# A change to a kernel

A Trainium2 kernel in Tile for eight cores. Each change is traced through the code before it is run; then its result is given, and at the end why.

## The inputs

From the reference program:

~~~python
kernel_name = 'mk_vit_tower_d1_tok_img256_r4_248e32'
~~~

The reference program's inputs, by name, type and shape, before any split over the cores:

~~~text
x: bfloat16 [32, 64, 64, 64]
L0_tok_ln_q_w: bfloat16 [64]
L0_tok_ln_q_b: bfloat16 [64]
L0_tok_Wq: bfloat16 [64, 64]
L0_tok_ln_kv_w: bfloat16 [64]
L0_tok_ln_kv_b: bfloat16 [64]
L0_tok_Wkv: bfloat16 [128, 64]
L0_tok_proj_w: bfloat16 [64, 64]
L0_tok_proj_b: bfloat16 [64]
L0_attn_Wx: bfloat16 [64, 128]
L0_attn_bx: bfloat16 [128]
L0_attn_Wbc: bfloat16 [64, 256]
L0_attn_bbc: bfloat16 [256]
L0_attn_Wd: bfloat16 [64, 128]
L0_attn_bd: bfloat16 [128]
L0_attn_Wy: bfloat16 [128, 64]
L0_attn_by: bfloat16 [64]
L0_ffn_w1s: bfloat16 [255, 64]
L0_ffn_b1s: bfloat16 [255]
L0_ffn_w2s: bfloat16 [255, 64, 64]
L0_ffn_b2s: bfloat16 [255, 64]
~~~

## The kernel

This version passes the check below.

~~~python
import numpy as np
import ml_dtypes
import concourse.bass as bass
from concourse import mybir
BF = mybir.dt.bfloat16
F32 = mybir.dt.float32
ALU = mybir.AluOpType
ACTF = mybir.ActivationFunctionType
AX = mybir.AxisListType
EPS = 1e-5
def input_shard_spec():
    return {"x": (("core_a", "core_b", "hbm"), None, None, None)}
def _consts():
    c = {}
    p = np.arange(128)
    c["ident"] = np.eye(128)
    big = np.zeros((128, 240))
    for img in range(2):
        for h in range(8):
            big[64 * img:64 * img + 64, 112 + 8 * img + h] = 1.0 / 64
    c["bigst"] = big
    big2 = np.zeros((128, 240))
    for i in range(128):
        big2[i, 112 + 8 * (i // 64) + (i % 64) // 8] = 1.0
    c["bighs"] = big2
    for par in range(2):
        m = np.zeros((128, 128))
        for r in range(128):
            j, img, h = r // 16, (r % 16) // 8, r % 8
            if j % 2 == par:
                m[r, 64 * img + 8 * h:64 * img + 8 * h + 8] = 1.0
        c["sel%d" % par] = m
    c["blk64"] = np.kron(np.eye(2), np.ones((64, 64))) / 64
    c["id16"] = np.eye(128) / 16
    c["ones"] = np.ones((128, 128))
    names, off, arrs = {}, 0, []
    for k, v in c.items():
        names[k] = (off, v.shape[1])
        off += v.shape[1]
        arrs.append(v)
    return names, np.concatenate(arrs, 1).astype(ml_dtypes.bfloat16)
def compute(tc, ins, mine):
    nc = tc.nc
    V, S, G, T = nc.vector, nc.scalar, nc.gpsimd, nc.tensor
    names, carr = _consts()
    cd = nc.inline_tensor(carr, name="kconsts")
    I = lambda k: ins[k]
    with tc.tile_pool(name="keep", bufs=1) as kp, tc.tile_pool(name="wk", bufs=2) as wp, \
            tc.tile_pool(name="ps", bufs=8, space=bass.MemoryType.PSUM) as pp:
        def psum(shape, dt=F32):
            return pp.tile(shape, dt, name="bank")
        def bank():
            return pp.tile([128, 512], F32, name="bank")
        S.preload_act_table_set("natural_log_exp_and_others")
        CT = kp.tile([128, carr.shape[1]], BF, name="CT")
        nc.scalar.dma_start(out=CT[:], in_=cd[:, :])
        C = lambda k: CT[:, names[k][0]:names[k][0] + names[k][1]]
        X = []
        for pr in range(2):
            t = kp.tile([128, 4096], BF, name="X%d" % pr)
            src = I("x")[2 * pr:2 * pr + 2].rearrange("i c h w -> (i c) (h w)")
            for q in range(4):
                nc.sync.dma_start(out=t[:, 1024 * q:1024 * q + 1024], in_=src[:, 1024 * q:1024 * q + 1024])
            X.append(t)
        def bcload(key, n):
            t = kp.tile([128, n], BF, name="bc_" + key)
            nc.gpsimd.dma_start(out=t[:], in_=I(key)[:].partition_broadcast(128))
            return t
        lnkw, lnkb = bcload("L0_tok_ln_kv_w", 64), bcload("L0_tok_ln_kv_b", 64)
        lnqw, lnqb = bcload("L0_tok_ln_q_w", 64), bcload("L0_tok_ln_q_b", 64)
        def nat2(src, name):
            t = kp.tile([128, 64], BF, name=name)
            nc.scalar.dma_start(out=t[0:64, :], in_=src)
            nc.scalar.dma_start(out=t[64:128, :], in_=src)
            return t
        kvw = I("L0_tok_Wkv")
        Wk = nat2(kvw[0:64, :], "Wk")
        Wv = nat2(kvw[64:128, :], "Wv")
        Wq = nat2(I("L0_tok_Wq")[:, :], "Wq")
        Pw = nat2(I("L0_tok_proj_w")[:, :], "Pw")
        def bdT(nat, name):
            b = kp.tile([128, 128], BF, name=name + "_n")
            V.memset(b[:], 0.0)
            V.tensor_copy(b[0:64, 0:64], nat[0:64, :])
            V.tensor_copy(b[64:128, 64:128], nat[64:128, :])
            ps = pp.tile([128, 128], BF, name="bank")
            T.transpose(ps[:], b[:], C("ident"))
            o = kp.tile([128, 128], BF, name=name)
            V.tensor_copy(o[:], ps[:])
            return o
        def lnfold(nat, w, b, scale, name):
            t = kp.tile([128, 64], F32, name=name + "_f")
            V.tensor_tensor(t[:], nat[:], w[:], ALU.mult)
            s = kp.tile([128, 1], F32, name=name + "_s")
            V.tensor_reduce(s[:], t[:], AX.X, ALU.add)
            V.tensor_scalar(s[:], s[:], 1.0 / 64, None, ALU.mult)
            cb = kp.tile([128, 64], BF, name=name + "_c")
            V.tensor_scalar(cb[:], t[:], s[:, 0:1], scale, ALU.subtract, ALU.mult)
            bias = None
            if b is not None:
                tb = kp.tile([128, 64], F32, name=name + "_tb")
                V.tensor_tensor(tb[:], nat[:], b[:], ALU.mult)
                bias = kp.tile([128, 1], F32, name=name + "_bi")
                V.tensor_reduce(bias[:], tb[:], AX.X, ALU.add)
                if scale != 1.0:
                    V.tensor_scalar(bias[:], bias[:], scale, None, ALU.mult)
            return bdT(cb, name), bias
        WkT, _ = lnfold(Wk, lnkw, None, 1.0, "WkT")
        WvT, vb = lnfold(Wv, lnkw, lnkb, 1.0, "WvT")
        WqT, qc = lnfold(Wq, lnqw, lnqb, 0.125, "WqT")
        PT = bdT(Pw, "PT")
        vbb = kp.tile([128, 1], BF, name="vbb")
        V.tensor_copy(vbb[:], vb[:])
        pbc = kp.tile([128, 1], BF, name="pbc")
        for i in range(2):
            nc.gpsimd.dma_start(out=pbc[64 * i:64 * i + 64, :], in_=I("L0_tok_proj_b")[:].rearrange("(p o) -> p o", o=1))
        c1p = psum([128, 1])
        T.matmul(c1p[:], PT[:], vbb[:], start=True, stop=True)
        c1 = kp.tile([128, 1], F32, name="c1")
        V.tensor_tensor(c1[:], c1p[:], pbc[:], ALU.add)
        WX = kp.tile([128, 4, 128], BF, name="WX")
        for i in range(2):
            sl = slice(64 * i, 64 * i + 64)
            nc.scalar.dma_start(out=WX[sl, 0, :], in_=I("L0_attn_Wx")[:, :])
            nc.scalar.dma_start(out=WX[sl, 1:3, :], in_=I("L0_attn_Wbc")[:, :].rearrange("c (k n) -> c k n", k=2))
            nc.scalar.dma_start(out=WX[sl, 3, :], in_=I("L0_attn_Wd")[:, :])
        bcolb = kp.tile([128, 4], BF, name="bcolb")
        nc.gpsimd.dma_start(out=bcolb[:, 0:1], in_=I("L0_attn_bx")[:].rearrange("(p o) -> p o", o=1))
        nc.gpsimd.dma_start(out=bcolb[:, 1:2], in_=I("L0_attn_bbc")[0:128].rearrange("(p o) -> p o", o=1))
        nc.gpsimd.dma_start(out=bcolb[:, 2:3], in_=I("L0_attn_bbc")[128:256].rearrange("(p o) -> p o", o=1))
        nc.gpsimd.dma_start(out=bcolb[:, 3:4], in_=I("L0_attn_bd")[:].rearrange("(p o) -> p o", o=1))
        bcol = kp.tile([128, 4], F32, name="bcol")
        V.tensor_copy(bcol[:], bcolb[:])
        Wy = kp.tile([128, 64], BF, name="Wy")
        nc.scalar.dma_start(out=Wy[:], in_=I("L0_attn_Wy")[:, :])
        rows = kp.tile([1, 320], BF, name="rows")
        V.memset(rows[:], 0.0)
        nc.gpsimd.dma_start(out=rows[:, 0:64], in_=I("L0_attn_by")[:].rearrange("(o n) -> o n", o=1))
        nc.gpsimd.dma_start(out=rows[:, 64:319], in_=I("L0_ffn_b1s")[:].rearrange("(o n) -> o n", o=1))
        ones1 = C("ones")[0:1, 0:128]
        w1n = kp.tile([128, 2, 128], BF, name="w1n")
        V.memset(w1n[:], 0.0)
        for i in range(2):
            nc.scalar.dma_start(out=w1n[:, 0, 64 * i:64 * i + 64], in_=I("L0_ffn_w1s")[0:128, :])
            nc.scalar.dma_start(out=w1n[0:127, 1, 64 * i:64 * i + 64], in_=I("L0_ffn_w1s")[128:255, :])
        w1T = kp.tile([128, 256], BF, name="w1T")
        for hf in range(2):
            ps = pp.tile([128, 128], BF, name="bank")
            T.transpose(ps[:], w1n[:, hf, :], C("ident"))
            V.tensor_copy(w1T[:, 128 * hf:128 * hf + 128], ps[:])
        W2 = kp.tile([64, 256, 64], BF, name="W2")
        V.memset(W2[:, 255:256, :], 0.0)
        w2v = I("L0_ffn_w2s").rearrange("n d o -> d n o")
        for q in range(5):
            nc.gpsimd.dma_start(out=W2[:, 51 * q:51 * q + 51, :], in_=w2v[:, 51 * q:51 * q + 51, :])
        b2 = kp.tile([128, 2, 64], BF, name="b2")
        V.memset(b2[:], 0.0)
        nc.scalar.dma_start(out=b2[:, 0, :], in_=I("L0_ffn_b2s")[0:128, :])
        nc.scalar.dma_start(out=b2[0:127, 1, :], in_=I("L0_ffn_b2s")[128:255, :])
        h2 = kp.tile([128, 8, 64], F32, name="h2")
        identf = kp.tile([128, 128], F32, name="identf")
        V.tensor_copy(identf[:], C("ident"))
        for pr in range(2):
            Xp = X[pr]
            Xv = Xp[:].rearrange("p (a s w t) -> p a s w t", a=16, s=4, w=16, t=4)
            red = psum([128, 256])
            for n in range(16):
                T.matmul(red[:], C("id16"), Xv[:, :, n // 4, :, n % 4], start=(n == 0), stop=(n == 15))
            redf = wp.tile([128, 256], F32, name="redf")
            S.copy(redf[:], red[:])
            redb = wp.tile([128, 2, 256], BF, name="redb")
            V.tensor_copy(redb[:, 0, :], redf[:])
            V.tensor_tensor(redb[:, 1, :], redf[:], redf[:], ALU.mult)
            st = psum([128, 2, 256])
            T.matmul(st[:], C("blk64"), redb[:], start=True, stop=True)
            def rstd_of(mean, ex2, n, nm):
                m2 = wp.tile([128, n], F32, name="m2" + nm)
                S.square(m2[:], mean)
                var = wp.tile([128, n], F32, name="var" + nm)
                V.tensor_tensor(var[:], ex2, m2[:], ALU.subtract)
                r = wp.tile([128, n], F32, name="r" + nm)
                V.tensor_scalar(var[:], var[:], 0.0, EPS, ALU.max, ALU.add)
                S.activation(var[:], var[:], ACTF.Ln)
                S.activation(r[:], var[:], ACTF.Exp, scale=-0.5)
                return r
            rq = rstd_of(st[:, 0, :], st[:, 1, :], 256, "q")
            qp = psum([128, 256])
            T.matmul(qp[:], WqT[:], redb[:, 0, :], start=True, stop=True)
            qt = wp.tile([128, 256], F32, name="qt")
            V.tensor_tensor(qt[:], qp[:], rq[:], ALU.mult)
            qe = wp.tile([128, 256, 4], BF, name="qe")
            V.tensor_scalar(qe[:], qt[:].unsqueeze(2).to_broadcast([128, 256, 4]), qc[:, 0:1], None, ALU.add)
            qev = qe[:].rearrange("p (a w) t -> p a (w t)", a=16)
            Xsq = wp.tile([128, 4096], BF, name="Xsq")
            for q in range(4):
                sl = slice(1024 * q, 1024 * q + 1024)
                G.tensor_tensor(Xsq[:, sl], Xp[:, sl], Xp[:, sl], ALU.mult)
            mean = bank()
            ex2 = bank()
            for j in range(8):
                lh = C("bigst")[:, 112 - 16 * j:240 - 16 * j]
                T.matmul(mean[:], lh, Xp[:, 512 * j:512 * j + 512], start=(j == 0), stop=(j == 7))
            for j in range(8):
                lh = C("bigst")[:, 112 - 16 * j:240 - 16 * j]
                T.matmul(ex2[:], lh, Xsq[:, 512 * j:512 * j + 512], start=(j == 0), stop=(j == 7))
            rk = rstd_of(mean[:], ex2[:], 512, "k")
            lg = bank()
            for j in range(8):
                kps = bank()
                T.matmul(kps[:], WkT[:], Xp[:, 512 * j:512 * j + 512], start=True, stop=True)
                kb = wp.tile([128, 512], BF, name="kb")
                S.copy(kb[:], kps[:])
                prod = wp.tile([128, 512], BF, name="prod")
                V.tensor_tensor(prod[:].rearrange("p (a s f) -> p a s f", a=2, s=4),
                                kb[:].rearrange("p (a s f) -> p a s f", a=2, s=4),
                                qev[:, 2 * j:2 * j + 2].unsqueeze(2).to_broadcast([128, 2, 4, 64]), ALU.mult)
                T.matmul(lg[:], C("bighs")[:, 112 - 16 * j:240 - 16 * j], prod[:], start=(j == 0), stop=(j == 7))
            L = wp.tile([128, 512], F32, name="L")
            V.tensor_tensor(L[:], lg[:], rk[:], ALU.mult)
            vw = lambda t: t[:].rearrange("p (a s w t) -> p a w s t", a=2, s=4, w=16, t=4)
            mx = wp.tile([128, 32], F32, name="mx")
            V.tensor_reduce(mx[:].rearrange("p (a w) -> p a w", a=2), vw(L), AX.XY, ALU.max)
            def bcst(t, a):
                return t[:].rearrange("p (a w) -> p a w", a=2)[:, a].unsqueeze(1).unsqueeze(3).to_broadcast([128, 4, 16, 4])
            L2 = wp.tile([128, 512], F32, name="L2")
            nw = lambda t, a: t[:].rearrange("p (a s w t) -> p a s w t", a=2, s=4, w=16, t=4)[:, a]
            for a in range(2):
                V.tensor_tensor(nw(L2, a), nw(L, a), bcst(mx, a), ALU.subtract)
            e = wp.tile([128, 512], F32, name="e")
            S.activation(e[:], L2[:], ACTF.Exp)
            sm = wp.tile([128, 32], F32, name="sm")
            V.tensor_reduce(sm[:].rearrange("p (a w) -> p a w", a=2), vw(e), AX.XY, ALU.add)
            rs = wp.tile([128, 32], F32, name="rs")
            V.reciprocal(rs[:], sm[:])
            er = wp.tile([128, 512], F32, name="er")
            V.tensor_tensor(er[:], e[:], rk[:], ALU.mult)
            at = wp.tile([128, 512], BF, name="at")
            for a in range(2):
                V.tensor_tensor(nw(at, a), nw(er, a), bcst(rs, a), ALU.mult)
            av = wp.tile([128, 4096], BF, name="av")
            for j in range(8):
                vps = bank()
                T.matmul(vps[:], WvT[:], Xp[:, 512 * j:512 * j + 512], start=True, stop=True)
                vbf = wp.tile([128, 512], BF, name="vbf")
                S.copy(vbf[:], vps[:])
                aps = bank()
                g = slice(32 * (j // 2), 32 * (j // 2) + 32)
                T.matmul(aps[:], C("sel%d" % (j % 2))[g, :], at[g, :], start=True, stop=True, tile_position=(32 * (j // 2), 0))
                V.tensor_tensor(av[:, 512 * j:512 * j + 512], aps[:], vbf[:], ALU.mult)
            h1p = psum([128, 256])
            avv = av[:].rearrange("p (a s w t) -> p a s w t", a=16, s=4, w=16, t=4)
            for n in range(16):
                T.matmul(h1p[:], PT[:], avv[:, :, n // 4, :, n % 4], start=(n == 0), stop=(n == 15))
            h1 = wp.tile([128, 256], F32, name="h1")
            V.scalar_tensor_tensor(h1[:], h1p[:], c1[:, 0:1], redf[:], ALU.add, ALU.add)
            hb = wp.tile([128, 2, 256], BF, name="hb")
            V.tensor_copy(hb[:, 0, :], h1[:])
            S.square(hb[:, 1, :], h1[:])
            st2 = psum([128, 2, 256])
            T.matmul(st2[:], C("blk64"), hb[:], start=True, stop=True)
            rh = rstd_of(st2[:, 0, :], st2[:, 1, :], 256, "q")
            xc = wp.tile([128, 256], F32, name="xc")
            V.tensor_tensor(xc[:], h1[:], st2[:, 0, :], ALU.subtract)
            xl = wp.tile([128, 256], BF, name="xl")
            V.tensor_tensor(xl[:], xc[:], rh[:], ALU.mult)
            yb = wp.tile([128, 2, 256], BF, name="yb")
            for i in range(2):
                sl = slice(64 * i, 64 * i + 64)
                p1 = psum([128, 2, 256])
                p2 = psum([128, 2, 256])
                for k in range(4):
                    T.matmul((p1 if k < 2 else p2)[:, k % 2, :], WX[sl, k, :], xl[sl, :], start=True, stop=True, tile_position=(64 * i, 0))
                th = wp.tile([128, 256], F32, name="th")
                S.activation(th[:], p2[:, 1, :], ACTF.Exp, bias=bcol[:, 3:4])
                V.tensor_scalar(th[:], th[:], 1.0, None, ALU.add)
                A = wp.tile([128, 256], F32, name="A")
                V.reciprocal(A[:], th[:])
                A1 = wp.tile([128, 256], F32, name="A1")
                V.tensor_scalar(A1[:], A[:], -1.0, 1.0, ALU.mult, ALU.add)
                u0 = wp.tile([128, 256], F32, name="u0")
                V.scalar_tensor_tensor(u0[:], p1[:, 1, :], bcol[:, 1:2], A1[:], ALU.add, ALU.mult)
                u = wp.tile([128, 256], F32, name="u")
                V.scalar_tensor_tensor(u[:], p1[:, 0, :], bcol[:, 0:1], u0[:], ALU.add, ALU.mult)
                hs = wp.tile([128, 256], F32, name="hs")
                V.tensor_tensor_scan(hs[:], A[:], u[:], 0.0, ALU.mult, ALU.add)
                V.scalar_tensor_tensor(yb[:, i, :], p2[:, 0, :], bcol[:, 2:3], hs[:], ALU.add, ALU.mult)
            for tt in range(2):
                tp = psum([128, 128])
                T.transpose(tp[:], h1[:, 128 * tt:128 * tt + 128], identf[:])
                hT = wp.tile([128, 128], F32, name="hT")
                S.copy(hT[:], tp[:])
                for i in range(2):
                    yp = psum([128, 64])
                    T.matmul(yp[:], yb[:, i, 128 * tt:128 * tt + 128], Wy[:], start=True, stop=False)
                    T.matmul(yp[:], ones1, rows[:, 0:64], start=False, stop=True)
                    V.tensor_tensor(h2[:, 4 * pr + 2 * i + tt, :], yp[:], hT[:, 64 * i:64 * i + 64], ALU.add)
        sq = kp.tile([128, 8, 64], F32, name="sq")
        V.tensor_tensor(sq[:], h2[:], h2[:], ALU.mult)
        s1 = kp.tile([128, 8], F32, name="s1")
        s2 = kp.tile([128, 8], F32, name="s2")
        V.tensor_reduce(s1[:], h2[:], AX.X, ALU.add)
        V.tensor_scalar(s1[:], s1[:], 1.0 / 64, None, ALU.mult)
        xn = kp.tile([128, 8, 64], F32, name="xn")
        V.tensor_tensor(xn[:], h2[:], s1[:].unsqueeze(2).to_broadcast([128, 8, 64]), ALU.subtract)
        V.tensor_tensor(sq[:], xn[:], xn[:], ALU.mult)
        V.tensor_reduce(s2[:], sq[:], AX.X, ALU.add)
        V.tensor_scalar(s2[:], s2[:], 1.0 / 64, EPS, ALU.mult, ALU.add)
        S.activation(s2[:], s2[:], ACTF.Ln)
        S.activation(s2[:], s2[:], ACTF.Exp, scale=-0.5)
        V.tensor_tensor(xn[:], xn[:], s2[:].unsqueeze(2).to_broadcast([128, 8, 64]), ALU.mult)
        HL = kp.tile([128, 8, 2, 64], BF, name="HL")
        V.tensor_copy(HL[:, :, 0, :], xn[:])
        V.tensor_tensor(HL[:, :, 1, :], xn[:], HL[:, :, 0, :], ALU.subtract)
        xT = kp.tile([128, 8, 128], BF, name="xT")
        for t in range(8):
            ps = pp.tile([128, 128], BF, name="bank")
            T.transpose(ps[:], HL[:, t].rearrange("p a b -> p (a b)"), C("ident"))
            S.copy(xT[:, t, :], ps[:])
        R = kp.tile([128, 8, 256], BF, name="R")
        M = kp.tile([128, 8, 256], F32, name="M")
        V.memset(R[:, :, 0:1], 1.0)
        V.memset(R[:, :, 255:256], 0.0)
        V.memset(M[:, :, 255:256], 0.0)
        B1 = kp.tile([128, 8, 256], BF, name="B1")
        sc = []
        for t in range(8):
            if t % 2 == 0:
                sc.append(psum([128, 2, 256]))
            o = sc[-1][:, t % 2, 0:255]
            T.matmul(o, xT[:, t, :], w1T[:, 0:255], start=True, stop=False)
            T.matmul(o, ones1, rows[:, 64:319], start=False, stop=True)
        for t2 in range(4):
            V.tensor_scalar(B1[:, 2 * t2:2 * t2 + 2, 0:255], sc[t2][:, :, 0:255], 0.0, None, ALU.is_gt)
        for lv in range(7):
            a, b = 2 ** lv - 1, 2 ** (lv + 1) - 1
            ch = R[:, :, 2 * a + 1:2 * b + 1].rearrange("p t (n c) -> p t n c", c=2)
            V.tensor_tensor(ch[:, :, :, 1], R[:, :, a:b], B1[:, :, a:b], ALU.mult)
            V.tensor_tensor(ch[:, :, :, 0], R[:, :, a:b], ch[:, :, :, 1], ALU.subtract)
        for t2 in range(4):
            V.tensor_tensor(M[:, 2 * t2:2 * t2 + 2, 0:255], sc[t2][:, :, 0:255], R[:, 2 * t2:2 * t2 + 2, 0:255], ALU.mult)
        Gm = kp.tile([128, 8, 256], BF, name="Gm")
        S.activation(M[:], M[:], ACTF.Abs)
        S.activation(Gm[:], M[:], ACTF.Gelu)
        fin = mine[:].rearrange("p (t c) -> p t c", t=8)
        for t in range(8):
            acc = psum([128, 64])
            for hf in range(2):
                ps = pp.tile([128, 128], BF, name="bank")
                T.transpose(ps[:], Gm[:, t, 128 * hf:128 * hf + 128], C("ident"))
                gT = wp.tile([128, 128], BF, name="gT")
                S.copy(gT[:], ps[:])
                T.matmul(acc[:], gT[:], b2[:, hf, :], start=(hf == 0), stop=False)
            for n8 in range(32):
                Y = psum([128, 8, 64])
                T.matmul(Y[:], xT[0:64, t, :], W2[:, 8 * n8:8 * n8 + 8, :], start=True, stop=True)
                Yg = wp.tile([128, 8, 64], BF, name="Yg")
                V.tensor_tensor(Yg[:], Y[:], Gm[:, t, 8 * n8:8 * n8 + 8].unsqueeze(2).to_broadcast([128, 8, 64]), ALU.mult)
                for n in range(8):
                    T.matmul(acc[:], C("ident"), Yg[:, n, :], start=False, stop=(n8 == 31 and n == 7))
            V.tensor_tensor(fin[:, t, :], acc[:], h2[:, t, :], ALU.add)
        return None
def kernel(tc, ins, outs):
    nc = tc.nc
    out = outs[0]
    with tc.tile_pool(name="fo", bufs=1) as fp:
        mine = fp.tile([128, 512], BF, name="mine")
        every = fp.tile([128, 8, 512], BF, name="every")
        compute_into(tc, ins, mine)
        with tc.collective(replica_groups=[list(range(8))], shared_outs=[every[:]], sems=1) as cc:
            (recv,) = cc.sems
            cc.remote_dma_broadcast_einops(every[:], mine[:], remote_sem=recv, repeat="R p f -> S p R f")
            cc.wait_inc(recv, 16, acquire=[every[:]])
        ov = out.rearrange("(r b) (tt p) c -> p r b tt c", r=8, tt=2)
        ev = every[:].rearrange("p r (b tt c) -> p r b tt c", b=4, tt=2)
        for r in range(8):
            for b in range(4):
                (nc.sync if r % 2 else nc.scalar).dma_start(out=ov[:, r, b], in_=ev[:, r, b])
def compute_into(tc, ins, mine):
    compute(tc, ins, mine)
~~~

## The check

Each version is built for the chip and then run in the instruction-level simulator with its race detector on. The run must end, and the outputs must be finite and agree with the reference within bounds. A version can fail by a data race, a semaphore race, a deadlock, NaN or inf, wrong values, a read of memory that it has not written, or a refusal by the build. The simulator fills memory that was never written with NaN and refuses most reads of bytes that still belong to an earlier tile. Tile gives a tile its slot at its first write; tiles of one tag take their slots in the order in which the code first writes them, while other ready work may be reordered; a deadlock over slots is found when the kernel is built.

## Change 1, to the kernel above

~~~diff
--- before.py
+++ after.py
@@ -33,19 +33,46 @@
     c["blk64"] = np.kron(np.eye(2), np.ones((64, 64))) / 64
     c["id16"] = np.eye(128) / 16
     c["ones"] = np.ones((128, 128))
+    wl = np.zeros((128, 128))
+    anc = np.zeros((128, 128))
+    need = np.zeros((128, 1))
+    lev = np.zeros((128, 2, 12))
+    for l in range(128):
+        n = 127 + l
+        lev[l, 1, 8 + l % 4] = 1
+        while n > 0:
+            par = (n - 1) // 2
+            right = n == 2 * par + 2
+            wl[par, l] = 1.0 if right else -1.0
+            need[l] += right
+            anc[l, par] = 1.0
+            n = par
+    for n in range(127):
+        d = int(np.log2(n + 1))
+        lev[n, 0, d if d < 6 else 6 + (n - 63) % 2] = 1
+    c["wl"] = wl
+    c["anc"] = anc
+    c["need"] = need
+    c["lev"] = lev.reshape(128, 24)
+    ex = np.zeros((128, 6, 128))
+    for k in range(6):
+        ex[64 + 2 * k, k, 0:64] = 1
+        ex[65 + 2 * k, k, 64:128] = 1
+    c["ex"] = ex.reshape(128, 768)
+    c["pad"] = np.zeros((128, 1))
     names, off, arrs = {}, 0, []
     for k, v in c.items():
         names[k] = (off, v.shape[1])
         off += v.shape[1]
         arrs.append(v)
     return names, np.concatenate(arrs, 1).astype(ml_dtypes.bfloat16)
-def compute(tc, ins, mine):
+def compute(tc, ins, kp):
     nc = tc.nc
     V, S, G, T = nc.vector, nc.scalar, nc.gpsimd, nc.tensor
     names, carr = _consts()
     cd = nc.inline_tensor(carr, name="kconsts")
     I = lambda k: ins[k]
-    with tc.tile_pool(name="keep", bufs=1) as kp, tc.tile_pool(name="wk", bufs=2) as wp, \
+    with tc.tile_pool(name="wk", bufs=2) as wp, \
             tc.tile_pool(name="ps", bufs=8, space=bass.MemoryType.PSUM) as pp:
         def psum(shape, dt=F32):
             return pp.tile(shape, dt, name="bank")
@@ -138,25 +165,73 @@
         nc.gpsimd.dma_start(out=rows[:, 0:64], in_=I("L0_attn_by")[:].rearrange("(o n) -> o n", o=1))
         nc.gpsimd.dma_start(out=rows[:, 64:319], in_=I("L0_ffn_b1s")[:].rearrange("(o n) -> o n", o=1))
         ones1 = C("ones")[0:1, 0:128]
+        F16 = mybir.dt.float16
+        ki = np.arange(128)
+        c16 = np.zeros((128, 128 + 32 + 128 + 1 + 1024))
+        c16[:, 0:128] = ki[:, None] < ki[None, :]
+        c16[:, 128:160] = ki[:, None] < 4 * np.arange(32)[None, :]
+        c16[:, 160:288] = 1.0
+        c16[:, 288] = ki
+        c16[:, 289:] = np.arange(1024)[None, :]
+        c16d = nc.inline_tensor(c16.astype(np.float16), name="kc16")
+        C16 = kp.tile([128, c16.shape[1]], F16, name="C16")
+        nc.scalar.dma_start(out=C16[:], in_=c16d[:, :])
+        iota = C16[:, 289:289 + 1024]
+        ones16 = C16[:, 160:288]
+        need = kp.tile([128, 1], F32, name="need")
+        V.tensor_copy(need[:], C("need"))
+        pk = kp.tile([128, 8], F32, name="pk")
+        for k in range(8):
+            V.tensor_scalar(pk[:, k:k + 1], C16[:, 288:289], 128.0 * k, None, ALU.add)
         w1n = kp.tile([128, 2, 128], BF, name="w1n")
         V.memset(w1n[:], 0.0)
+        b1c = kp.tile([128, 2], BF, name="b1c")
+        V.memset(b1c[:], 0.0)
+        b1v = I("L0_ffn_b1s")[:].rearrange("(p o) -> p o", o=1)
+        nc.gpsimd.dma_start(out=b1c[0:127, 0:1], in_=b1v[0:127, :])
+        nc.gpsimd.dma_start(out=b1c[:, 1:2], in_=b1v[127:255, :])
+        b1f = kp.tile([128, 2], F32, name="b1f")
+        V.tensor_copy(b1f[:], b1c[:])
         for i in range(2):
-            nc.scalar.dma_start(out=w1n[:, 0, 64 * i:64 * i + 64], in_=I("L0_ffn_w1s")[0:128, :])
-            nc.scalar.dma_start(out=w1n[0:127, 1, 64 * i:64 * i + 64], in_=I("L0_ffn_w1s")[128:255, :])
+            nc.scalar.dma_start(out=w1n[0:127, 0, 64 * i:64 * i + 64], in_=I("L0_ffn_w1s")[0:127, :])
+            nc.scalar.dma_start(out=w1n[:, 1, 64 * i:64 * i + 64], in_=I("L0_ffn_w1s")[127:255, :])
         w1T = kp.tile([128, 256], BF, name="w1T")
         for hf in range(2):
             ps = pp.tile([128, 128], BF, name="bank")
             T.transpose(ps[:], w1n[:, hf, :], C("ident"))
             V.tensor_copy(w1T[:, 128 * hf:128 * hf + 128], ps[:])
-        W2 = kp.tile([64, 256, 64], BF, name="W2")
-        V.memset(W2[:, 255:256, :], 0.0)
+        LB = kp.tile([128, 2, 76], BF, name="LB")
+        V.memset(LB[:, :, 12:76], 0.0)
+        V.tensor_copy(LB[:, :, 0:12], C("lev").rearrange("p (a b) -> p a b", a=2))
+        nc.scalar.dma_start(out=LB[0:127, 0, 12:76], in_=I("L0_ffn_b2s")[0:127, :])
+        nc.scalar.dma_start(out=LB[:, 1, 12:76], in_=I("L0_ffn_b2s")[127:255, :])
+        W2 = kp.tile([128, 32, 6, 64], BF, name="W2")
         w2v = I("L0_ffn_w2s").rearrange("n d o -> d n o")
-        for q in range(5):
-            nc.gpsimd.dma_start(out=W2[:, 51 * q:51 * q + 51, :], in_=w2v[:, 51 * q:51 * q + 51, :])
-        b2 = kp.tile([128, 2, 64], BF, name="b2")
-        V.memset(b2[:], 0.0)
-        nc.scalar.dma_start(out=b2[:, 0, :], in_=I("L0_ffn_b2s")[0:128, :])
-        nc.scalar.dma_start(out=b2[0:127, 1, :], in_=I("L0_ffn_b2s")[128:255, :])
+        Wt = kp.tile([128, 10, 64], BF, name="Wt")
+        def wload(dst, lo, hi, step=1, dup=1):
+            src = w2v[:, lo:hi:step, :]
+            if dup > 1:
+                for q in range(dup):
+                    nc.sync.dma_start(out=dst[:, q::dup, :], in_=src)
+            else:
+                nc.sync.dma_start(out=dst, in_=src)
+        for h_, o_ in ((0, 0), (1, 1)):
+            sl = slice(64 * h_, 64 * h_ + 64)
+            if h_ == 0:
+                wload(Wt[sl, 0:2, :], 0, 1, 1, 2)
+                wload(Wt[sl, 2:10, :], 3, 7, 1, 2)
+                wload(W2[sl, :, 2, :], 15, 31, 1, 2)
+            else:
+                wload(Wt[sl, 0:2, :], 1, 3)
+                wload(Wt[sl, 2:10, :], 7, 15)
+                wload(W2[sl, :, 2, :], 31, 63)
+            wload(W2[sl, :, 3, :], 63 + h_, 127, 2)
+            wload(W2[sl, :, 4, :], 127 + h_, 255, 4)
+            wload(W2[sl, :, 5, :], 129 + h_, 255, 4)
+        G.tensor_copy(W2[:, :, 0, :].rearrange("p (a b) o -> p a b o", a=2), Wt[:, 0:2, :].unsqueeze(2).to_broadcast([128, 2, 16, 64]))
+        G.tensor_copy(W2[:, :, 1, :].rearrange("p (a b) o -> p a b o", a=8), Wt[:, 2:10, :].unsqueeze(2).to_broadcast([128, 8, 4, 64]))
+        Z = kp.tile([128, 6, 1280], BF, name="Z")
+        G.memset(Z[:, :, 1024:1280], 0.0)
         h2 = kp.tile([128, 8, 64], F32, name="h2")
         identf = kp.tile([128, 128], F32, name="identf")
         V.tensor_copy(identf[:], C("ident"))
@@ -311,54 +386,149 @@
         HL = kp.tile([128, 8, 2, 64], BF, name="HL")
         V.tensor_copy(HL[:, :, 0, :], xn[:])
         V.tensor_tensor(HL[:, :, 1, :], xn[:], HL[:, :, 0, :], ALU.subtract)
-        xT = kp.tile([128, 8, 128], BF, name="xT")
+        xT = kp.tile([128, 1024], BF, name="xT")
+        ps = pp.tile([128, 1024], BF, name="bank")
         for t in range(8):
-            ps = pp.tile([128, 128], BF, name="bank")
-            T.transpose(ps[:], HL[:, t].rearrange("p a b -> p (a b)"), C("ident"))
-            S.copy(xT[:, t, :], ps[:])
-        R = kp.tile([128, 8, 256], BF, name="R")
-        M = kp.tile([128, 8, 256], F32, name="M")
-        V.memset(R[:, :, 0:1], 1.0)
-        V.memset(R[:, :, 255:256], 0.0)
-        V.memset(M[:, :, 255:256], 0.0)
-        B1 = kp.tile([128, 8, 256], BF, name="B1")
-        sc = []
+            T.transpose(ps[:, 128 * t:128 * t + 128], HL[:, t].rearrange("p a b -> p (a b)"), C("ident"))
+        S.copy(xT[:, 0:512], ps[:, 0:512])
+        V.tensor_copy(xT[:, 512:1024], ps[:, 512:1024])
+        XG = kp.tile([128, 8, 76], BF, name="XG")
+        G.tensor_copy(XG[:, :, 0:64], HL[:, :, 0, :])
+        Bt = kp.tile([128, 1024], BF, name="Bt")
+        GA = kp.tile([128, 2, 1024], BF, name="GA")
+        AB = kp.tile([128, 2, 1024], BF, name="AB")
+        hs_ = lambda q: slice(512 * q, 512 * q + 512)
+        for hf in range(2):
+            for q in range(2):
+                sp = bank()
+                T.matmul(sp[:], w1T[:, 128 * hf:128 * hf + 128], xT[:, hs_(q)], start=True, stop=True)
+                if hf == 0:
+                    V.tensor_scalar(Bt[:, hs_(q)], sp[:], b1f[:, 0:1], 0.0, ALU.add, ALU.is_gt)
+                S.activation(AB[:, hf, hs_(q)], sp[:], ACTF.Abs, bias=b1f[:, hf:hf + 1])
+        OH = kp.tile([128, 1024], F16, name="OH")
+        for q in range(2):
+            cp = bank()
+            T.matmul(cp[:], C("wl"), Bt[:, hs_(q)], start=True, stop=True)
+            V.tensor_scalar(OH[:, hs_(q)], cp[:], need[:, 0:1], None, ALU.is_equal)
+        CS = kp.tile([128, 1024], F16, name="CS")
+        V.tensor_tensor_scan(CS[:], OH[:], OH[:], 0.0, ALU.add, ALU.bypass)
+        for hf in range(2):
+            S.activation(GA[:, hf, :], AB[:, hf, :], ACTF.Gelu)
+        offp = psum([128, 1])
+        T.matmul(offp[:], C16[:, 0:128], CS[:, 1023:1024], start=True, stop=True)
+        stp = psum([1, 32])
+        T.matmul(stp[:], CS[:, 1023:1024], C16[:, 128:160], start=True, stop=True)
+        offm = kp.tile([128, 1], F32, name="offm")
+        V.tensor_scalar(offm[:], offp[:], -1.0, None, ALU.add)
+        MS = kp.tile([128, 1024], F16, name="MS")
+        V.scalar_tensor_tensor(MS[:], CS[:], offm[:, 0:1], OH[:], ALU.add, ALU.mult)
+        slp = psum([128, 8])
         for t in range(8):
-            if t % 2 == 0:
-                sc.append(psum([128, 2, 256]))
-            o = sc[-1][:, t % 2, 0:255]
-            T.matmul(o, xT[:, t, :], w1T[:, 0:255], start=True, stop=False)
-            T.matmul(o, ones1, rows[:, 64:319], start=False, stop=True)
-        for t2 in range(4):
-            V.tensor_scalar(B1[:, 2 * t2:2 * t2 + 2, 0:255], sc[t2][:, :, 0:255], 0.0, None, ALU.is_gt)
-        for lv in range(7):
-            a, b = 2 ** lv - 1, 2 ** (lv + 1) - 1
-            ch = R[:, :, 2 * a + 1:2 * b + 1].rearrange("p t (n c) -> p t n c", c=2)
-            V.tensor_tensor(ch[:, :, :, 1], R[:, :, a:b], B1[:, :, a:b], ALU.mult)
-            V.tensor_tensor(ch[:, :, :, 0], R[:, :, a:b], ch[:, :, :, 1], ALU.subtract)
-        for t2 in range(4):
-            V.tensor_tensor(M[:, 2 * t2:2 * t2 + 2, 0:255], sc[t2][:, :, 0:255], R[:, 2 * t2:2 * t2 + 2, 0:255], ALU.mult)
-        Gm = kp.tile([128, 8, 256], BF, name="Gm")
-        S.activation(M[:], M[:], ACTF.Abs)
-        S.activation(Gm[:], M[:], ACTF.Gelu)
-        fin = mine[:].rearrange("p (t c) -> p t c", t=8)
+            T.matmul(slp[:, t:t + 1], MS[:, 128 * t:128 * t + 128], ones16[:, 0:1], start=True, stop=True)
+        slot = kp.tile([128, 8], F32, name="slot")
+        V.tensor_copy(slot[:], slp[:])
+        PT_ = kp.tile([128, 8, 1024], BF, name="PT_")
         for t in range(8):
-            acc = psum([128, 64])
-            for hf in range(2):
-                ps = pp.tile([128, 128], BF, name="bank")
-                T.transpose(ps[:], Gm[:, t, 128 * hf:128 * hf + 128], C("ident"))
-                gT = wp.tile([128, 128], BF, name="gT")
-                S.copy(gT[:], ps[:])
-                T.matmul(acc[:], gT[:], b2[:, hf, :], start=(hf == 0), stop=False)
-            for n8 in range(32):
-                Y = psum([128, 8, 64])
-                T.matmul(Y[:], xT[0:64, t, :], W2[:, 8 * n8:8 * n8 + 8, :], start=True, stop=True)
-                Yg = wp.tile([128, 8, 64], BF, name="Yg")
-                V.tensor_tensor(Yg[:], Y[:], Gm[:, t, 8 * n8:8 * n8 + 8].unsqueeze(2).to_broadcast([128, 8, 64]), ALU.mult)
-                for n in range(8):
-                    T.matmul(acc[:], C("ident"), Yg[:, n, :], start=False, stop=(n8 == 31 and n == 7))
-            V.tensor_tensor(fin[:, t, :], acc[:], h2[:, t, :], ALU.add)
-        return None
+            V.tensor_scalar(PT_[:, t, :], iota, slot[:, t:t + 1], None, ALU.is_equal)
+        GM = kp.tile([128, 2, 1024], BF, name="GM")
+        V.tensor_tensor(GM[:, 1, :], GA[:, 1, :], OH[:], ALU.mult)
+        OHb = kp.tile([128, 1024], BF, name="OHb")
+        G.tensor_copy(OHb[:], OH[:])
+        for q in range(2):
+            rp = bank()
+            T.matmul(rp[:], C("anc"), OHb[:, hs_(q)], start=True, stop=True)
+            V.tensor_tensor(GM[:, 0, hs_(q)], rp[:], GA[:, 0, hs_(q)], ALU.mult)
+        h2b = kp.tile([128, 8, 64], F32, name="h2b")
+        for t4 in range(2):
+            gp = psum([128, 4, 76])
+            for t in range(4):
+                tt = 4 * t4 + t
+                for hf in range(2):
+                    T.matmul(gp[:, t, :], GM[:, hf, 128 * tt:128 * tt + 128], LB[:, hf, :], start=(hf == 0), stop=(hf == 1))
+            S.copy(XG[:, 4 * t4:4 * t4 + 4, 64:76], gp[:, :, 0:12])
+            V.tensor_tensor(h2b[:, 4 * t4:4 * t4 + 4, :], gp[:, :, 12:76], h2[:, 4 * t4:4 * t4 + 4, :], ALU.add)
+        I32 = mybir.dt.int32
+        sf = kp.tile([1, 32], F32, name="sf")
+        V.tensor_copy(sf[:], stp[:])
+        kf = kp.tile([1, 32], F32, name="kf")
+        V.tensor_scalar(kf[:], sf[:], 256.0, None, ALU.is_ge)
+        V.scalar_tensor_tensor(kf[:], sf[:], 512.0, kf[:], ALU.is_ge, ALU.add)
+        V.scalar_tensor_tensor(kf[:], sf[:], 768.0, kf[:], ALU.is_ge, ALU.add)
+        iv = kp.tile([1, 8, 2, 4], I32, name="iv")
+        s84 = lambda t: t[:].rearrange("o (a b) -> o a b", b=4)
+        V.tensor_copy(iv[:, :, 0, :], s84(sf))
+        V.scalar_tensor_tensor(iv[:, :, 1, :], s84(kf), 256.0, s84(sf), ALU.mult, ALU.add)
+        le = kp.tile([1, 3, 32], F32, name="le")
+        for j in range(3):
+            V.tensor_scalar(le[:, j, :], sf[:], 256.0 * (j + 1), None, ALU.is_le)
+        ng = kp.tile([1, 4], F32, name="ng")
+        V.memset(ng[:], 1.0)
+        V.tensor_reduce(ng[:, 0:3], le[:], AX.X, ALU.add)
+        ig = kp.tile([1, 4], I32, name="ig")
+        V.tensor_scalar(ig[:], ng[:], -1.0, 384.0, ALU.add, ALU.mult)
+        XS = kp.tile([128, 1024], BF, name="XS")
+        GS = kp.tile([128, 1024], BF, name="GS")
+        for q in range(2):
+            xp = bank()
+            for t in range(8):
+                T.matmul(xp[0:76, :], XG[:, t, :], PT_[:, t, hs_(q)], start=(t == 0), stop=(t == 7))
+            S.copy(XS[0:64, hs_(q)], xp[0:64, :])
+            V.tensor_copy(XS[64:128, hs_(q)], xp[0:64, :])
+            S.copy(GS[64:76, hs_(q)], xp[64:76, :])
+        for c in range(6):
+            for q in range(2):
+                gb = bank()
+                T.matmul(gb[:], C("ex")[64:76, 128 * c:128 * c + 128], GS[64:76, hs_(q)], start=True, stop=True, tile_position=(64, 0))
+                if c % 2 == 0:
+                    V.tensor_tensor(Z[:, c, hs_(q)], gb[:], XS[:, hs_(q)], ALU.mult)
+                else:
+                    gbs = wp.tile([128, 512], BF, name="gbs")
+                    S.copy(gbs[:], gb[:])
+                    V.tensor_tensor(Z[:, c, hs_(q)], gbs[:], XS[:, hs_(q)], ALU.mult)
+        SB = kp.tile([128, 1024], F16, name="SB")
+        for q in range(2):
+            sbp = bank()
+            T.matmul(sbp[:], ones16, MS[:, hs_(q)], start=True, stop=True)
+            S.copy(SB[:, hs_(q)], sbp[:])
+        P_ = kp.tile([128, 8, 1024], BF, name="P_")
+        for k in range(8):
+            V.tensor_scalar(P_[:, k, :], SB[:], pk[:, k:k + 1], None, ALU.is_equal)
+        return dict(h2b=h2b, P_=P_, Z=Z, W2=W2, iv=iv, ig=ig, kp=kp, ident=C("ident"))
+def windows(tc, d, mine, wk):
+    nc = tc.nc
+    V, S, T = nc.vector, nc.scalar, nc.tensor
+    Z, W2, iv, ig = d["Z"], d["W2"], d["iv"], d["ig"]
+    why = "prefix sums of token counts, at most 1024 tokens per core; group index below 32"
+    PE = [mybir.EngineType.PE]
+    with tc.tile_pool(name="psw", bufs=1, space=bass.MemoryType.PSUM) as pw:
+        F = pw.tile([64, 4, 512], F32, name="F")
+        Ff = F[:].rearrange("p a b -> p (a b)")
+        W2f = W2[:].rearrange("p g c o -> p (g c o)")
+        _, gv = nc.values_load_multi_w_load_instructions(ig[0:1, 0:4], engines=PE, min_val=0, max_val=31 * 384, skip_runtime_bounds_check_because=why)
+        for j in range(3):
+            for c in range(6):
+                T.matmul(F[:, j + 1, 0:256], W2f[:, bass.ds(gv[j] + 64 * c, 64)], Z[:, c, 256 * (j + 1):256 * (j + 2)], start=(c == 0), stop=(c == 5))
+        for b in range(8):
+            _, s0 = nc.values_load_multi_w_load_instructions(iv[0:1, b, 0, :], engines=PE, min_val=0, max_val=1024, skip_runtime_bounds_check_because=why)
+            _, s1 = nc.values_load_multi_w_load_instructions(iv[0:1, b, 1, :], engines=PE, min_val=0, max_val=1792, skip_runtime_bounds_check_because=why)
+            sv = list(s0) + list(s1)
+            for k in range(4):
+                for c in range(6):
+                    T.matmul(Ff[:, bass.ds(sv[4 + k], 256)], W2[:, 4 * b + k, c, :], Z[:, c, bass.ds(sv[k], 256)], start=(c == 0), stop=(c == 5), skip_group_check=True)
+        Fs = wk.tile([64, 1024], BF, name="Fs")
+        fv = lambda a: a.rearrange("p (a b) -> p a b", b=256)
+        S.copy(fv(Fs[:, 0:512]), F[:, 0:2, 0:256])
+        V.tensor_copy(fv(Fs[:, 512:1024]), F[:, 2:4, 0:256])
+        tp = pw.tile([128, 8, 64], BF, name="tp")
+        for k in range(8):
+            T.transpose(tp[:, k, :], Fs[:, 128 * k:128 * k + 128], d["ident"][0:64, 0:64])
+        FT = wk.tile([128, 8, 64], BF, name="FT")
+        V.tensor_copy(FT[:], tp[:])
+        up = pw.tile([128, 8, 64], F32, name="up")
+        for t in range(8):
+            for k in range(8):
+                T.matmul(up[:, t, :], d["P_"][:, k, 128 * t:128 * t + 128], FT[:, k, :], start=(k == 0), stop=(k == 7))
+        V.tensor_tensor(mine[:].rearrange("p (t c) -> p t c", t=8), up[:], d["h2b"][:], ALU.add)
 def kernel(tc, ins, outs):
     nc = tc.nc
     out = outs[0]
@@ -376,4 +546,6 @@
             for b in range(4):
                 (nc.sync if r % 2 else nc.scalar).dma_start(out=ov[:, r, b], in_=ev[:, r, b])
 def compute_into(tc, ins, mine):
-    compute(tc, ins, mine)
+    with tc.tile_pool(name="keep", bufs=1) as kp:
+        d = compute(tc, ins, kp)
+        windows(tc, d, mine, kp)
~~~

### Trace

1. The diff, in order.
   - `_consts` gains `wl`, `anc`, `need`, `lev`, `ex`, `pad`, so `CT` grows from 1248 to 2298 columns.
   - `compute` takes `kp` from outside. Pool `keep` is now opened in `compute_into` and stays open across `compute` and `windows`.
   - New fp16 `C16`, plus `need`, `pk`, `b1c`, `b1f`, `LB`. `w1n` is split 127/128.
   - `W2` becomes [128,32,6,64], with new `Wt` and `Z`; `b2` goes.
   - The routing block (`R`, `M`, `B1`, `Gm`) gives way to one-hot leaf, scan, slot, gather and gate tiles.
   - `windows` adds pool `psw`, register loads on PE and dynamic matmuls into `F`.

2. Leaf routing. Does `is_equal` against `need` pick exactly one leaf? `wl[par,l]` is +1 for a right step and -1 for a left one. The sum reaches the count of rights only if every right node has bit 1 and every left node bit 0. The old `ch[:, :, :, 1]` was the product with B1 at child 2n+2, the same sense. Row 127 of half 0 has zero weights and bias, so its bit is 0. The logic holds.

3. Slots. `CS` is a running count per leaf of at most 1024, which fp16 holds exactly. `C16[:, 0:128]` gives the exclusive prefix, so `MS` is 0..1023 for the owning leaf and 0 elsewhere. `slot` sums it per token and `SB` broadcasts it. `stp` at g=0 is 0. Exact.

4. Weight packing.
   - Chunk 2: rows 0:64 take nodes 15..30, each twice; rows 64:128 take 31..62.
   - Chunk 3 takes 63+h in steps of 2, 32 nodes.
   - Chunks 4 and 5 start at 127+h and 129+h in steps of 4; the last ones are 251, 252, 253, 254.
   - `Wt` at 0:2 gives node 0 twice and nodes 1,2; at 2:10 it gives 3..6 twice and 7..14.
   - `lev` puts depths 0..5 in columns 0..5, depth 6 in 6..7 and leaves in 8..11, matching `ex` pair by pair.
   - All 128 rows of `W2` are written before the window matmuls.

5. Windows. Could a dynamic store cross a bank or leave a read column unwritten?
   - Start 0 gives kf 0 and columns 0..255 of bank 0.
   - Start 300 gives kf 1, offset 556, so columns 44..299 of bank 1.
   - Start 1024 gives kf 3, offset 1792, ending at 2048 exactly. Its read of `Z` ends at 1280, inside the memset tail.
   - Columns 0..255 of banks 1..3 are filled first, for the group found by `is_le`.
   - Later groups overwrite from their own start on. Each six-matmul group ends before the next `start=True` in that bank.
   
   A group longer than 256 tokens is carried by the prefilled banks. Closed.

6. PSUM. `psw` holds `F` in 4 banks, `tp` in 1 and `up` in 1: six, after `ps` has closed. In `ps`, `stp` is followed by `slp`, two `rp` and two `gp` before `sf` reads it, within eight buffers. GpSimd's new copies and memset touch only SBUF. ScalarE and VectorE both read `sp`, `xp`, `gp`; those are tracked accesses to one tile, which get semaphores. No fault here.

7. Partitions. `GS[64:76]` is written before `T.matmul(gb[:], C("ex")[64:76,...], GS[64:76,...])`, and the row position is 64, matching both operands. `XS[64:128]` is written from `xp[0:64]`. Nothing unwritten is read.

8. SBUF space. Pool `keep` has `bufs=1` and a distinct name per tile, so no slot is shared. Does it still fit beside `wk`, which is open throughout `compute`? The Trainium skill's SBUF page gives 224 KiB per partition, about 208 KiB usable after the descriptor scratch.
   - Passing code, `keep`: `CT` 2496, `X` 16384, weights and folds to `w1T` about 7900, `W2` 32768, `b2` 256, `h2`, `identf` and the LN tiles about 10800, `R`, `M`, `B1`, `Gm` 20480. About 91070.
   - `fo`: 1024 + 8192 = 9216.
   - `wk`, one copy: `Xsq` and `av` 16384; `redf`, `redb`, `qt` 3072; three q-statistics 3072; three k-statistics 6144; `qe` 2048; `kb`, `prod`, `at`, `vbf` 4096; `L`, `L2`, `e`, `er` 8192; `mx`, `sm`, `rs` 384; `h1`, `hb`, `xc`, `xl`, `yb` 4608; six scan tiles 6144; `hT` 512; `gT` and `Yg` 1280. That is 55936, doubled 111872.
   - Total about 212160 of about 212800 bytes. The passing code fits by under 1 KiB, so the sum of slots is consistent with the limit.

9. The new total.
   - Removed from `keep`: 8192 by the smaller `W2`, 20480 for `R`, `M`, `B1`, `Gm`, 256 for `b2`; together 28928.
   - Added: `CT` 2100, `C16` 2626, `LB` 304, `Wt` 1280, `Z` 15360, `XG` 1216, `Bt` 2048, `GA` and `AB` 8192, `OH`, `CS`, `MS` 6144, `PT_` 16384, `GM` 4096, `OHb` 2048, `h2b` 2048, `XS` and `GS` 4096, `SB` 2048, `P_` 16384. These come to about 86400. Small tiles add several hundred bytes, and `Fs` and `FT` 3072 more after `wk` closes.
   - `wk` swaps `gT` and `Yg` for `gbs` (1024): minus 512 over two buffers.
   
   While `wk` is open the need is about 212160 + 86400 - 28928 - 512, near 269000 bytes or 263 KiB. That exceeds 208 KiB and also the physical 224 KiB. `PT_` and `P_` alone take 32 KiB, and the `wk` tiles of the attention phase keep their 107 KiB until the `with` ends.

10. Could something free that space in time? Nothing printed closes `wk` before the routing block; the `with` for `wk` spans all of `compute`, and `gbs` is still drawn from it there. Moving `keep` outward only lengthens its life. The pool rule gives each tag its own `bufs` slots, so dead tiles such as `X` do not lend their bytes to `P_`.

11. Weighing. The arithmetic of routing, packing and windows closes. The fp16 scan output and the register loads are lesser doubts that the Trainium skill does not settle. The space overrun is some 55 KiB, does not depend on the schedule, and is met while the kernel is being built, before any simulation. The forecast is a refusal for lack of SBUF.

Verdict before the run: the build refuses it (chance of passing: 14 in 100).

### Result

The version was refused by the build.

~~~text
ValueError: Not enough space for pool "wk" with 108.75 kb per partition, max_allocated=0 in MemoryType.SB. There was 49.625 kb per partition left
Pool allocated at kernel.py:83
~~~

## Trying a fix

Step 9 found this: pool `wk` needs 108.75 kb, its figure of 111872 less 512, and only 49.625 kb remains beside `keep` and `fo`. The one-hot, gather and gate tiles belong in a pool opened after `wk` closes, since no attention line uses them.

~~~diff
--- before.py
+++ after.py
@@ -387,4 +387,19 @@
         V.tensor_copy(HL[:, :, 0, :], xn[:])
         V.tensor_tensor(HL[:, :, 1, :], xn[:], HL[:, :, 0, :], ALU.subtract)
+        return dict(HL=HL, w1T=w1T, b1f=b1f, C=C, C16=C16, need=need, pk=pk, LB=LB, W2=W2, Z=Z, h2=h2)
+def route(tc, r, kp):
+    nc = tc.nc
+    V, S, G, T = nc.vector, nc.scalar, nc.gpsimd, nc.tensor
+    F16 = mybir.dt.float16
+    HL, w1T, b1f, C, C16 = [r[k] for k in ("HL", "w1T", "b1f", "C", "C16")]
+    need, pk, LB, W2, Z, h2 = [r[k] for k in ("need", "pk", "LB", "W2", "Z", "h2")]
+    iota = C16[:, 289:289 + 1024]
+    ones16 = C16[:, 160:288]
+    with tc.tile_pool(name="wr", bufs=2) as wp, \
+            tc.tile_pool(name="psr", bufs=8, space=bass.MemoryType.PSUM) as pp:
+        def psum(shape, dt=F32):
+            return pp.tile(shape, dt, name="bank")
+        def bank():
+            return pp.tile([128, 512], F32, name="bank")
         xT = kp.tile([128, 1024], BF, name="xT")
         ps = pp.tile([128, 1024], BF, name="bank")
@@ -548,4 +563,6 @@
 def compute_into(tc, ins, mine):
     with tc.tile_pool(name="keep", bufs=1) as kp:
-        d = compute(tc, ins, kp)
-        windows(tc, d, mine, kp)
+        r = compute(tc, ins, kp)
+        with tc.tile_pool(name="late", bufs=1) as lp:
+            d = route(tc, r, lp)
+            windows(tc, d, mine, lp)
~~~

`keep` falls to about 80 KiB, so attention needs 9 + 80 + 106.75, about 196 KiB. Afterwards `late` takes about 69 KiB and `wr` 2 KiB, about 160 KiB in all. Both fit under 208 KiB. PSUM pools follow one another: `ps`, `psr`, `psw`. The refusal came before any simulation, so the register loads, the dynamic matmul offsets and the fp16 scan are untested and remain the main risk. Chance of passing: 66 in 100.

The patched version passed the check.

The run confirms that moving the routing tiles into `late`, opened once `wk` has closed, makes both phases fit; the patched version was not run on a chip. The patch cures the fault and keeps the whole change. It gives up any overlap in which a `late` tile is written while its bytes still belong to `wk`. `Z` and `W2` stay in `keep`: `W2` and the zero tail of `Z` are still written in `compute` and can overlap attention, while the rest of `Z` is written in `route`. The opening of this section credits step 9 with figures that it does not give: 111872 is the count of step 8, and 49.625 kb comes from the refusal.

## Why change 1 failed

Without `offset=`, an SBUF pool takes its tags times its `bufs` and must fit beside every SBUF pool still open. For tiles given neither `tag=` nor `offset=`, as here, each name in a one-buffer pool has its own slot, so a dead tile lends nothing to a later one of another name; this is the pool rule of step 10, set against the usable SBUF that step 8 takes from the Trainium skill. Before the change `wk` fitted with two buffers because `keep` was some 60 KiB smaller.

On a chip. The build refuses this version, so no program exists and nothing reaches a chip.

The trace in hindsight. The forecast was right, and steps 8 to 10 decided it. Step 9 is false in "`Fs` and `FT` 3072 more after `wk` closes": they come from `keep`, passed as `windows(tc, d, mine, kp)`, and the space reported as left matches only if they are reserved beforehand. So "near 269000 bytes or 263 KiB" should be about 273500 bytes, 267 KiB, and step 11's "some 55 KiB" should be 59.125 KiB. "Several hundred bytes" for the small tiles is a little over 1100. The refusal settled the space doubt and nothing else. The patched version then ran with the scan, the windows and the register loads unchanged, and passed, so those doubts of step 11 did not come true in the simulator.

To carry over. When a change adds large tiles to an outer one-buffer pool, sum every tag of that pool, late-written ones included, and add the tags times `bufs` of every other SBUF pool open at the same time, against the usable SBUF per partition.
